# A change to a kernel

A Trainium2 kernel in raw Bass. Each change is traced through the code before it is run; then its result is given, and at the end why.

## The inputs

From the reference program:

~~~python
kernel_name = 'mk_xattn_ffn_d2_seqx_r4_55fe3f'
~~~

The reference program's inputs, by name, type and shape:

~~~text
x: float32 [4, 1024, 256]
ctx_1024: float32 [4, 64, 256]
mask_Bx1xSxS2_ik0: int32 [4, 1, 1024, 64]
L0_xattn_Wq: float32 [256, 256]
L0_xattn_bq: float32 [256]
L0_xattn_Wk: float32 [256, 256]
L0_xattn_bk: float32 [256]
L0_xattn_Wv: float32 [256, 256]
L0_xattn_bv: float32 [256]
L0_xattn_Wo: float32 [256, 256]
L0_xattn_bo: float32 [256]
L0_ffn_q_w: float32 [256, 256]
L0_ffn_k_w: float32 [256, 256]
L0_ffn_v_w: float32 [256, 256]
L0_ffn_out_w: float32 [256, 256]
L0_ffn_gate_w: float32 [256, 256]
L0_ffn_gate_b: float32 [256]
L0_ffn_scale_w: float32 [16, 16]
L0_ffn_n1_g: float32 [256]
L0_ffn_n1_b: float32 [256]
L0_ffn_n2_g: float32 [256]
L0_ffn_n2_b: float32 [256]
L0_ffn_moe_gate_w: float32 [256, 8]
L0_ffn_moe_gate_b: float32 [8]
L0_ffn_w1: float32 [8, 256, 512]
L0_ffn_b1: float32 [8, 512]
L0_ffn_ln_g: float32 [8, 512]
L0_ffn_ln_b: float32 [8, 512]
L0_ffn_w2: float32 [8, 512, 256]
L0_ffn_b2: float32 [8, 256]
L0_ffn_res_scale: float32 [8]
L1_xattn_Wq: float32 [256, 256]
L1_xattn_bq: float32 [256]
L1_xattn_Wk: float32 [256, 256]
L1_xattn_bk: float32 [256]
L1_xattn_Wv: float32 [256, 256]
L1_xattn_bv: float32 [256]
L1_xattn_Wo: float32 [256, 256]
L1_xattn_bo: float32 [256]
L1_ffn_Wg: float32 [8, 256]
L1_ffn_W1: float32 [8, 512, 256]
L1_ffn_W2: float32 [8, 256, 512]
L1_ffn_W3: float32 [8, 512, 256]
~~~

## The kernel

This version passes the check below. Parts that the changes do not touch are left out, as marked.

~~~python
import concourse.bass as bass
from concourse import mybir
from contextlib import ExitStack
fp32 = mybir.dt.float32
bf16 = mybir.dt.bfloat16
i32 = mybir.dt.int32
u32 = mybir.dt.uint32
ALU = mybir.AluOpType
ACT = mybir.ActivationFunctionType
X = mybir.AxisListType.X
ds = bass.ds
P = 128
B, S, D = 4, 1024, 256
SC = 64
H = 16
DK = D // H
HALVES = D // P
TOKENS = B * S
TILES = TOKENS // P
CT = 4
CW = CT * P
CHUNKS = TOKENS // CW
HH = H // HALVES
# ... lines 24 to 26 left out
class Kit:
    def __init__(self, nc, ctx, prefix):
        self.nc, self.ctx, self.prefix = nc, ctx, prefix
# ... lines 30 to 36 left out
            def _(pool):
                first = 0
                for i, number in enumerate(self.numbers):
                    if i + 1 == len(self.numbers) or self.numbers[i + 1] != number + 1:
                        pool.sem_clear(range(self.numbers[first], number + 1))
                        first = i + 1
    def sb(self, name, shape, dt=fp32):
        return self.ctx.enter_context(self.nc.sbuf_tensor(self.prefix + name, shape, dt))
    def ps(self, name, shape):
        return self.ctx.enter_context(self.nc.psum_tensor(self.prefix + name, shape, fp32))
    def sem(self, name):
        semaphore = self.ctx.enter_context(self.nc.semaphore(self.prefix + name))
        self.numbers.append(semaphore.num)
        return semaphore
def bc(ap, axis, shape):
    return ap.unsqueeze(axis).broadcast_to(shape)
# ... lines 53 to 57 left out
class Context:
    def __init__(self, kit, w):
        self.w, self.loaded, self.issued = w, kit.sem("loaded"), False
        self.x_rest_loaded = None
        self.wts = kit.sb("wts", [P, 4, HALVES, D])
        self.ctxT = kit.sb("ctxT", [P, HALVES, B, 2, SC])
        self.bqk, self.bv, self.bo = kit.sb("bqk", [P, 2, HALVES]), kit.sb("bv", [P, D]), kit.sb("bo", [P, D])
    def issue(self, sp):
        w = self.w
        loads = [(self.wts[:], w["wts"].rearrange("f (k p) n -> p f k n", p=P))]
        loads += [(self.ctxT[:, k, :, twice, :], w["ctxT"][k * P:(k + 1) * P]) for twice in range(2) for k in range(HALVES)]
        loads += [(self.bqk[:], w["bqk"]), (self.bv[:], w["bv"].partition_broadcast(P)),
                  (self.bo[:], w["bo"].partition_broadcast(P))]
# ... lines 71 to 77 stand in the diff
    with ExitStack() as ctx:
        kit = Kit(nc, ctx, name + "_")
        sb, ps, sem = kit.sb, kit.ps, kit.sem
        kblk = sb("kblk", [P, B, HALVES, HH, SC])
        vblk = sb("vblk", [P, B, H // 2, 2, DK])
        if masked:
# ... lines 84 to 86 left out
            fillT = sb("fillT", [P, TOKENS], bf16)
            identrep = sb("identrep", [P, HH, SC], bf16)
        kbias = sb("kbias", [P, HALVES, HH])
        stats, mv = sb("stats", [P, 2, CT, 6]), sb("mv", [P, 2, CT, 2])
# ... lines 91 to 97 stand in the diff
        pT = sb("pT", [P, H // 2, CW])
# ... lines 99 to 104 stand in the diff
        mask_loaded, filled, identb_made, kbias_made = sem("mask_loaded"), sem("filled"), sem("identb_made"), sem("kbias_made")
        k_psum, kblk_made, v_psum, v_cleared, v_made = sem("k_psum"), sem("kblk_made"), sem("v_psum"), sem("v_cleared"), sem("v_made")
        v_banks = [cols[:, 2 + b // 2, b % 2 * D:(b % 2 + 1) * D] for b in range(B)]
        stats_done, ln_stats, var_done, rstd_ready = sem("stats_done"), sem("ln_stats"), sem("var_done"), sem("rstd_ready")
        xn_ready, xnT_psum, xnT_ready = sem("xn_ready"), sem("xnT_psum"), sem("xnT_ready")
        q_psum, qT_ready, bo_added = sem("q_psum"), sem("qT_ready"), sem("bo_added")
        rows_ready, max_done, mT_psum, mT_ready = sem("rows_ready"), sem("max_done"), sem("mT_psum"), sem("mT_ready")
        cols_ready, exp_ready, shapes_made, max_copied = sem("cols_ready"), sem("exp_ready"), sem("shapes_made"), sem("max_copied")
# ... lines 113 to 122 stand in the diff
                    sp.dma_start(mask_i[:], mask.rearrange("(t p) k -> p t k", p=P)).then_inc(mask_loaded, 16)
            @block.vector
            def _(dve):
                def place_values():
                    dve.wait_ge(v_cleared, 1)
                    for b in range(B):
                        dve.wait_ge(v_psum, 2 * (b // 2) + 2)
                        for a in range(2):
                            part = slice(SC * a, SC * (a + 1))
# ... lines 132 to 134 left out
                def place_key_bias():
                    dve.wait_ge(context.loaded, context.count)
                    nc.vector.tensor_tensor(kbias[:], bc(bqk[:, 1], 2, [P, HALVES, HH]), bc(headmask[:], 1, [P, HALVES, HH]),
                                            ALU.mult).then_inc(kbias_made, 1)
                def place_fill():
                    if masked:
                        nc.vector.tensor_copy(identb[:], ident[:]).then_inc(identb_made, 1)
                        for r in range(2):
                            part = slice(SC * r, SC * (r + 1))
                            nc.vector.tensor_copy(identrep[part], bc(ident[part, part], 1, [SC, HH, SC])).then_inc(identb_made, 1)
                        dve.wait_ge(mask_loaded, 16)
                        nc.vector.tensor_scalar(fill2[:, :, 0], mask_i[:], 0.0, FILL, ALU.is_equal, ALU.mult).then_inc(filled, 1)
                def moments(c):
# ... lines 148 to 158 left out
                def normalize_x(c):
# ... lines 160 to 178 left out
                def invert(c):
                    dve.wait_ge(den_psum, c + 1)
                    if c >= 1:
                        dve.wait_ge(spread_psum, c)
                    nc.vector.reciprocal(rden[:], front[:, 0, 0:P]).then_inc(rden_ready, 1)
                def normalize_o(c):
# ... lines 185 to 187 left out
                    nc.vector.tensor_tensor(split(oS[:]), split(oS[:]), front[:].rearrange("p r (h x) -> p h r x", h=HALVES),
                                            ALU.mult).then_inc(oT_ready, 1)
                def add_residual(c):
                    dve.wait_ge(bo_added, c + 1)
                    for bank in range(2):
                        dve.wait_ge(y_psum, 2 * c + bank + 1)
                        xs = x_sb[:, ds(CT * c + 2 * bank, 2), :]
                        nc.vector.tensor_tensor(xs, front[:, bank].rearrange("p (t d) -> p t d", t=2), xs,
                                                ALU.add).then_inc(y_added, 1)
                def attend(c):
                    if c >= 1:
                        invert(c - 1)
                    if c + 1 < CHUNKS:
                        maximum(c + 1, 0)
                    if c >= 1:
                        normalize_o(c - 1)
                    for t in (1, 2):
                        if c + 1 < CHUNKS:
                            maximum(c + 1, t)
                    if c >= 1:
# ... lines 208 to 226 stand in the diff
                normalize_o(CHUNKS - 1)
                add_residual(CHUNKS - 1)
            @block.gpsimd
            def _(pool):
                def make_rstd(c):
                    par = c % 2
                    pool.wait_ge(ln_stats, CT * (c + 1))
                    nc.gpsimd.tensor_tensor(var[:, par], mv[:, par, :, 1], eps_pow[:, 0], ALU.add).then_inc(var_done, 1)
                    pool.wait_ge(var_done, c + 1)
                    if c >= 2:
                        pool.wait_ge(xn_ready, CT * (c - 1))
                    nc.gpsimd.tensor_tensor(rstd[:, par], var[:, par], eps_pow[:, 1], ALU.pow).then_inc(rstd_ready, 1)
                def add_output_bias(c):
                    pool.wait_ge(xn_ready, CT * (c + 1))
                    xs = x_sb[:, CT * c:CT * (c + 1)]
                    nc.gpsimd.tensor_tensor(xs, xs, bc(bo[:], 1, [P, CT, D]), ALU.add).then_inc(bo_added, 1)
                def make_selector():
                    nc.gpsimd.memset(sel[:], 0.0).then_inc(shapes_made, 1)
                    for g in range(4):
                        pool.wait_ge(shapes_made, g + 1)
                        nc.gpsimd.affine_select(out=sel[:], in_=sel[:], compare_op=ALU.not_equal, fill=-1.0,
                                                base=-(32 * g + HH * (g // 2) + 2 * (g % 2)),
                                                pattern=[[-4, HALVES], [-1, 2], [0, SC]], channel_multiplier=1).then_inc(shapes_made, 1)
                def make_shares():
                    nc.gpsimd.memset(share[:], 0.0).then_inc(shapes_made, 1)
                    for a in range(2):
                        pool.wait_ge(shapes_made, 6 + a)
                        part = share[SC * a:SC * (a + 1)].rearrange("p j (b h) -> p j b h", b=2)
                        nc.gpsimd.affine_select(out=part, in_=part, compare_op=ALU.not_equal, fill=1.0, base=-a,
                                                pattern=[[-2, H // 2], [0, 2], [1, H]], channel_multiplier=0).then_inc(shapes_made, 1)
                    pool.wait_ge(shapes_made, 8)
                def make_spread():
                    nc.gpsimd.memset(spread[:], 0.0).then_inc(shapes_made, 1)
                    for r in range(2):
                        for j in range(2):
                            pool.wait_ge(shapes_made, 9 + 2 * r + j)
                            nc.gpsimd.affine_select(out=spread[:, j], in_=spread[:, j], compare_op=ALU.not_equal, fill=1.0,
# ... lines 264 to 271 stand in the diff
                        pool.wait_ge(shapes_made, 5)
                    if c == 3:
                        make_shares()
                    if c == 4:
                        make_spread()
                pool.wait_ge(context.loaded, context.count)
# ... lines 278 to 280 left out
            def _(act):
                def evacuate_xnT(c):
                    act.wait_ge(xnT_psum, c + 1)
                    if c >= 2:
                        act.wait_ge(q_psum, 2 * (c - 1))
# ... lines 286 to 292 stand in the diff
                    nc.scalar.activation(spread_out, cols[:, half, 0:B * SC].rearrange("p (b k) -> p b k", b=B), ACT.Identity,
                                         bias=kbias[:, half, h:h + 1], scale=headmask[:, h:h + 1]).then_inc(kblk_made, 1)
                def evacuate_fillT(c):
                    act.wait_ge(fill_psum, c + 1)
                    nc.scalar.activation(fillT[:, CW * c:CW * (c + 1)], cols[:, c % 4], ACT.Copy).then_inc(fillT_ready, 1)
                def exponential(c, half):
# ... lines 299 to 302 left out
                    for part in range(2):
                        nc.scalar.activation(pT[:, 4 * half + 2 * part:4 * half + 2 * part + 2], cols[:, 2 * part:2 * part + 2],
                                             ACT.Exp, scale=SCALE).then_inc(exp_ready, 1)
# ... lines 306 to 309 left out
                        act.wait_ge(o_psum, HALVES * c + half + 1)
                        nc.scalar.activation(oS[:, half], front[:, half], ACT.Copy).then_inc(oS_ready, 1)
                def evacuate_mT(c):
                    act.wait_ge(mT_psum, c + 1)
# ... lines 314 to 323 stand in the diff
                        evacuate_qT(c, half)
                    if c < 4:
                        act.wait_ge(k_psum, HALVES)
                        for n in range(4 * c, 4 * (c + 1)):
                            place_keys(n // HH, n % HH)
# ... lines 329 to 342 left out
            def _(pe):
                def transpose_xn(c):
                    pe.wait_ge(xn_ready, CT * (c + 1))
# ... lines 346 to 351 left out
                    last.then_inc(xnT_psum, 1)
                def project_q(c):
                    pe.wait_ge(xnT_ready, c + 1)
                    for half in range(HALVES):
                        if c >= 1:
                            pe.wait_ge(qT_ready, 2 * c + half - 1)
# ... lines 358 to 367 left out
                def scores(c, t):
# ... lines 369 to 371 left out
                    tokens = slice(n * P, (n + 1) * P)
                    if masked:
                        pe.wait_ge(fillT_ready, c + 1)
                        for r in range(2):
                            part = slice(SC * r, SC * (r + 1))
                            nc.tensor.matmul(rows[:, r], fillT[part, tokens], identrep[part], start=True, stop=False)
# ... lines 378 to 384 stand in the diff
                def transpose_max(c):
                    pe.wait_ge(max_copied, CT * (c + 1))
                    if c >= 1:
                        pe.wait_ge(exp_ready, 4 * c)
                    elif masked:
                        pe.wait_ge(fillT_ready, CHUNKS)
                    for t in range(CT):
                        last = nc.tensor.matmul(cols[:, 0, t * P:(t + 1) * P], mxr[c % 2][:, t], ident[:],
                                                start=True, stop=True)
                    last.then_inc(mT_psum, 1)
                def weights_of(c, half):
# ... lines 396 to 399 left out
                    tokens = slice(c * CW, (c + 1) * CW)
                    if masked:
                        for g in (0, 2, 1, 3):
                            part = slice(SC * (g // 2), SC * (g // 2 + 1))
# ... lines 404 to 410 stand in the diff
                        last = nc.tensor.matmul(cols[:, g], sel[part, half], mT[part], start=False, stop=True)
                    last.then_inc(cols_ready, 1)
                def weigh_values(c):
                    if c >= 1:
# ... lines 415 to 428 left out
                def spread_inverses(c):
                    pe.wait_ge(oS_ready, 2 * (c + 1))
                    pe.wait_ge(rden_ready, c + 1)
                    for half in range(HALVES):
                        for j in range(2):
                            for r in range(2):
                                part = slice(SC * r, SC * (r + 1))
# ... lines 436 to 467 left out
                pe.wait_ge(context.loaded, context.count)
                for half in range(HALVES):
                    for k in range(HALVES):
                        last = nc.tensor.matmul(cols[:, half, 0:B * SC], wts[:, 1, k, half * P:(half + 1) * P],
                                                ctxT[:, k, :, 0, :], start=(k == 0), stop=(k == HALVES - 1))
                    last.then_inc(k_psum, 1)
                for b in range(B):
                    for k in range(HALVES):
# ... lines 476 to 486 stand in the diff
                pe.wait_ge(shapes_made, 13)
                if masked:
                    pe.wait_ge(identb_made, 3)
# ... lines 490 to 497 stand in the diff
                denominators(CHUNKS - 1)
                spread_inverses(CHUNKS - 1)
                project_out(CHUNKS - 1)
# ... lines 501 to 509 left out
def self_attention(nc, x_sb, src_sb, attn, ident, eps_pow, w, q_parts, k_parts, v_dram, m_dram):
# ... lines 511 to 519 left out
    LOW, HIGH = slice(0, PAIRED), slice(PAIRED, GH)
# ... lines 521 to 541 left out
        proj, kit = Kit(nc, ctx, "sp_"), Kit(nc, ctx, "sa_")
        sb, ps, sem = kit.sb, kit.ps, kit.sem
# ... lines 544 to 548 left out
        qT, th, qrest, krest = halves(e[1], 0), halves(e[1], 1), halves(e[2], 0), halves(e[2], 1)
        swcol = proj.sb("swcol", [P, HALVES])
        swblk = proj.sb("swblk", [P, HALVES, P])
        stats, mv = proj.sb("stats", [P, CT, 6]), proj.sb("mv", [P, CT, 2])
        var, rstd = proj.sb("var", [P, CT]), proj.sb("rstd", [P, CT])
# ... lines 554 to 571 left out
        loaded, vt_ones, blk_made = proj.sem("loaded"), proj.sem("vt_ones"), proj.sem("blk_made")
        stats_done, ln_stats, var_done, rstd_ready = (proj.sem("stats_done"), proj.sem("ln_stats"), proj.sem("var_done"),
                                                      proj.sem("rstd_ready"))
        xn_ready, xnT_psum, srcT_ready = proj.sem("xn_ready"), proj.sem("xnT_psum"), proj.sem("srcT_ready")
        v_psum, v_ready, q_psum, k_psum, z_psum = (proj.sem("v_psum"), proj.sem("v_ready"), proj.sem("q_psum"),
                                                   proj.sem("k_psum"), proj.sem("z_psum"))
        qT_ready, th_ready, q_scaled = proj.sem("qT_ready"), proj.sem("th_ready"), proj.sem("q_scaled")
# ... lines 579 to 684 left out
                def make_rstd(c):
                    pool.wait_ge(ln_stats, CT * (c + 1))
                    nc.gpsimd.tensor_tensor(var[:], mv[:, :, 1], eps_pow[:, 0], ALU.add).then_inc(var_done, 1)
                    pool.wait_ge(var_done, c + 1)
                    if c >= 1:
                        pool.wait_ge(xn_ready, CT * c)
                    nc.gpsimd.tensor_tensor(rstd[:], var[:], eps_pow[:, 1], ALU.pow).then_inc(rstd_ready, 1)
                    pool.wait_ge(rstd_ready, c + 1)
# ... lines 693 to 761 left out
                def maximum(a, k):
                    head, t, half, use = k // (2 * CT), k // 2 % CT, k % 2, a_use(a, k)
                    dve.wait_ge(a_filled, use + 1)
                    nc.vector.tensor_reduce(mhalf[a % 2][:, half, head:head + PAIRED + 1:PAIRED, t], aps[a_slot(use)][:], axis=X,
                                            op=ALU.max).then_inc(a_used, 1)
# ... lines 767 to 789 left out
                def normalize_x(c):
                    dve.wait_ge(rstd_ready, c + 1)
                    dve.wait_ge(ln_stats, CT * (c + 1))
                    for t in range(CT):
                        nc.vector.tensor_scalar(src_sb[:, CT * c + t], x_sb[:, CT * c + t], mv[:, t, 0:1], rstd[:, t:t + 1],
                                                ALU.subtract, ALU.mult).then_inc(xn_ready, 1)
# ... lines 796 to 1087 left out
REGION = TOKENS + P
MT = TILES + E8 - 1
# ... lines 1090 to 1093 left out
        kit = Kit(nc, ctx, "ao_")
        src_sb, ident = src_rows[:, :, 0:D], k["ident"]
        mark, before, slot_i, tile_expert, tile_row = (routing[n] for n in ("mark", "before", "slot_i", "tile_expert", "tile_row"))
        TABLE, CONSTANTS = E8 + 1, 6
        sb, ps, sem = kit.sb, kit.ps, kit.sem
# ... lines 1099 to 1110 left out
        expert, shift = sb("expert", [1, MT]), sb("shift", [1, MT])
# ... lines 1112 to 1115 left out
        stats, mv = ([sb(f"{n}{i}", [P, CT, k]) for i in range(2)] for n, k in (("stats", 6), ("mv", 2)))
        var, rstd = ([sb(f"{n}{i}", [P, CT]) for i in range(2)] for n in ("var", "rstd"))
# ... lines 1118 to 1120 left out
        gate_loaded, loaded, cleared = sem("gate_loaded"), sem("loaded"), sem("cleared")
# ... lines 1122 to 1125 left out
        stats_done, ln_stats, var_done, rstd_ready = sem("stats_done"), sem("ln_stats"), sem("var_done"), sem("rstd_ready")
# ... lines 1127 to 1170 left out
                def invert(c):
                    par = c % 2
                    pool.wait_ge(ln_stats, CT * (c + 1))
                    if c >= 2:
                        pool.wait_ge(yn_ready, CT * (c - 1))
                    nc.gpsimd.tensor_tensor(var[par][:], mv[par][:, :, 1], eps_pow[:, 0], ALU.add).then_inc(var_done, 1)
                    pool.wait_ge(var_done, c + 1)
                    nc.gpsimd.tensor_tensor(rstd[par][:], var[par][:], eps_pow[:, 1], ALU.pow).then_inc(rstd_ready, 1)
# ... lines 1179 to 1414 left out
def expert_tiles(nc, ident, eps_pow, w, ew, tile_expert, tile_row, gathered_in, moe_out, y_stored):
    U, AHEAD, LOADED, KEPT = 4, 3, 6, len(y_stored)
    with ExitStack() as ctx:
        kit = Kit(nc, ctx, "ex_")
        sb, ps, sem = kit.sb, kit.ps, kit.sem
# ... lines 1420 to 1425 left out
        stats, mv = sb("stats", [P, 2, 6]), sb("mv", [P, 2, 2])
        var, rstd = sb("var", [P, 2]), sb("rstd", [P, 2])
# ... lines 1428 to 1433 left out
        xT_psum, xT_ready, h_psum, hb_ready, stats_done, ln_stats = (sem("xT_psum"), sem("xT_ready"), sem("h_psum"),
                                                                     sem("hb_ready"), sem("stats_done"), sem("ln_stats"))
        token_kept = sem("token_kept")
        var_done, rstd_ready, hn_ready = sem("var_done"), sem("rstd_ready"), sem("hn_ready")
# ... lines 1438 to 1444 left out
        with nc.Block() as block:
# ... lines 1446 to 1543 left out
                def finish(k, j):
                    e = expert(dve, k)
                    dve.wait_ge(y_psum, k + 1)
                    dve.wait_ge(xb_ready, k + 3)
                    nc.vector.scalar_tensor_tensor(out=xb[k % KEPT][:], in0=yps[j % 2][:, 0:D], scalar=ew["rs"][:, ds(e, 1)],
                                                   in1=xb[k % KEPT][:], op0=ALU.mult, op1=ALU.add).then_inc(y_ready, 1)
# ... lines 1550 to 1568 left out
            def _(pool):
                def make_rstd(k, j):
                    par = slice(j % 2, j % 2 + 1)
                    pool.wait_ge(ln_stats, k + 1)
                    nc.gpsimd.tensor_tensor(var[:, par], mv[:, j % 2, 1:2], eps_pow[:, 0, 0:1], ALU.add).then_inc(var_done, 1)
                    pool.wait_ge(var_done, k + 1)
                    nc.gpsimd.tensor_tensor(rstd[:, par], var[:, par], eps_pow[:, 1, 0:1], ALU.pow).then_inc(rstd_ready, 1)
# ... lines 1576 to 1591 left out
                def scatter(k, j):
                    pool.wait_ge(y_ready, k + 3)
                    pool.indirect_dma_start(out=moe_out, out_offset=bass.IndirectOffsetOnAxis(ap=token[k % KEPT][:, 0:1], axis=0),
# ... lines 1595 to 1598 left out
                add_b2(0, 0, 0)
                for k in range(AHEAD):
                    make_rstd(k, k)
# ... lines 1602 to 1700 stand in the diff
                trif=sb("trif", [P, P]), tri=sb("tri", [P, P], bf16), ones=sb("ones", [P, P], bf16))
def make_constants(nc, kit, k, load):
    made = kit.sem("constants_made")
    with nc.Block() as block:
        @block.sync
        def _(sp):
            load(sp)
# ... lines 1708 to 1735 left out
        context.x_rest_loaded = rest_loaded
# ... lines 1737 to 1740 left out
def self_attention_moe(nc, kit, x_sb, k, w, make_next_context, next_layer):
# ... lines 1742 to 1745 left out
    gathered_in = nc.dram_tensor("expert_in", (E8 * REGION + (E8 - 1) * P, ROW), fp32, kind="Internal").ap()
    moe_out = nc.dram_tensor("moe_out", (TOKENS + (2 * E8 - 1) * P, D), fp32, kind="Internal").ap()
    ident, eps_pow = k["ident"], k["eps_pow"]
    w = dict(w, headmask=k["headmask"])
    with ExitStack() as ctx:
        own = Kit(nc, ctx, "sm_")
        src_rows = own.sb("src", [P, TILES, ROW])
        src_sb = src_rows[:, :, 0:D]
        wsum = own.sb("wsum", [P, TILES])
        with ExitStack() as ctx2:
# ... lines 1756 to 1761 left out
            routing = dict(mark=sb("mark", [P, TILES, E8], bf16), before=sb("before", [P, TILES + 1, E8], bf16),
                           slot_i=sb("slot_i", [P, TILES], i32),
                           tile_expert=sb("tile_expert", [1, MT], i32), tile_row=sb("tile_row", [1, MT], i32),
                           scattered=kit.sem("tokens_scattered"))
            y_stored = [kit.sem(f"rows_stored{i}") for i in range(6)]
# ... lines 1767 to 1770 left out
            def issue(sp, loads, semaphore):
                for dst, source in loads:
                    sp.dma_start(dst, source).then_inc(semaphore, 16)
                return 16 * len(loads)
            def load_vectors(sp):
                ew["b_count"] = issue(sp, [(ew["b1"][:].rearrange("p e f -> p (e f)"), w["b1"].partition_broadcast(P)),
                                          (ew["b2"][:].rearrange("p e f -> p (e f)"), w["b2"].partition_broadcast(P)),
                                          (ew["g"][:], w["ln_g"]), (ew["bt"][:], w["ln_b"]),
                                          (ew["rs"][:], w["res_scale"].partition_broadcast(P))], ew["b_loaded"])
            def load_w1(sp):
                ew["w_count"] = issue(sp, [(ew["w1"][:, half], w["w1"][:, half * P:(half + 1) * P, :].rearrange("e p f -> p e f"))
                                          for half in range(HALVES)], ew["w_loaded"])
            def load_w2(sp, f):
                ew["w_count"] += issue(sp, [(ew["w2"][:, f], w["w2"][:, f * P:(f + 1) * P, :].rearrange("e p d -> p e d"))],
                                       ew["w_loaded"])
# ... lines 1786 to 1794 stand in the diff
def token_scores(nc, x_sb, ident, eps_pow, w, sc, sc_rows, xn_dram, out):
    with ExitStack() as ctx:
        kit = Kit(nc, ctx, "ts_")
        sb, ps, sem = kit.sb, kit.ps, kit.sem
        turnstile = sem("turnstile")
        wg = sb("wg", [P, HALVES, E8])
        stats, mv = [sb(f"stats{i}", [P, CT, 6]) for i in range(2)], [sb(f"mv{i}", [P, CT, 2]) for i in range(2)]
        var, rstd = sb("var", [P, 2, CT]), sb("rstd", [P, 2, CT])
        xn = [sb(f"xn{i}", [P, CT, D]) for i in range(2)]
# ... lines 1804 to 1808 left out
        loaded, x_stored = sem("loaded"), sem("x_stored")
        xn_stored, spread = [sem(f"xn_stored{i}") for i in range(2)], sem("spread")
        stats_done, ln_stats, var_done, rstd_ready = sem("stats_done"), sem("ln_stats"), sem("var_done"), sem("rstd_ready")
        xn_ready, xnT_psum, xnT_ready, s_psum, s_ready = (sem("xn_ready"), sem("xnT_psum"), sem("xnT_ready"), sem("s_psum"),
# ... lines 1813 to 1817 left out
        with nc.Block() as block:
            @block.sync
            def _(sp):
                sp.dma_start(wg[:], w["Wg"].rearrange("(k p) e -> p k e", p=P)).then_inc(loaded, 16)
                sp.dma_start(out.rearrange("(t p) d -> p t d", p=P), x_sb[:]).then_inc(x_stored, 16)
# ... lines 1823 to 1841 left out
                def moments(c, par):
                    if later(c, 2):
                        dve.wait_ge(xn_ready, CT * (c - 1))
                    for t in range(CT):
                        nc.vector.bn_stats(stats[par][:, t], x_sb[:, ds(CT * c + t, 1), :]).then_inc(stats_done, 1)
                    passed(dve, stats_done, CT * (c + 1), turnstile)
                    for t in range(CT):
                        nc.vector.bn_aggr(mv[par][:, t], stats[par][:, t]).then_inc(ln_stats, 1)
# ... lines 1850 to 1863 left out
            def _(pool):
                def body(i, par, c, more):
                    pool.wait_ge(ln_stats, CT * (c + 1))
                    nc.gpsimd.tensor_tensor(var[:, par], mv[par][:, :, 1], eps_pow[:, 0], ALU.add).then_inc(var_done, 1)
                    pool.wait_ge(var_done, c + 1)
                    nc.gpsimd.tensor_tensor(rstd[:, par], var[:, par], eps_pow[:, 1], ALU.pow).then_inc(rstd_ready, 1)
                turns(pool, body)
# ... lines 1871 to 1911 left out
def choose_tokens(nc, k, sc, sc_rows, idx, wt, load_experts, gather):
    STEPS, TRIED, EARLY = 15, 3, 3
    LOW, HIGH = 32, CAP // 32
    with ExitStack() as ctx:
        kit = Kit(nc, ctx, "ct_")
        sb, sem = kit.sb, kit.sem
# ... lines 1918 to 1920 left out
        digits, shift, tries = (sb(n, [P, STEPS, TRIED], i32) for n in ("digits", "shift", "tries"))
        lane, same = sb("lane", [P, P], i32), sb("same", [P, P], bf16)
        trineg, mask, onesf = sb("trineg", [P, P], bf16), sb("mask", [P, 2 * E8, TILES]), sb("onesf", [P, P])
# ... lines 1924 to 1943 left out
        step, made, lane_made, same_ready = sem("step"), sem("made"), sem("lane_made"), sem("same_ready")
# ... lines 1945 to 1952 left out
            def _(sp):
                load_experts(sp)
# ... lines 1955 to 2144 left out
        kit = Kit(nc, ctx, "sw_")
        sb, ps, sem = kit.sb, kit.ps, kit.sem
# ... lines 2147 to 2163 left out
            def _(sp):
                for e in range(E8 - 3):
                    sp.wait_ge(y_psum, CAPT * (e + 1))
                    load(sp, e + 3, e % 3)
# ... lines 2168 to 2298 left out
def decoder(nc, a, out):
    with ExitStack() as ctx:
        kit = Kit(nc, ctx, "x_")
        x_sb = kit.sb("x", [P, TILES, D])
        of = lambda layer: {name[len(layer):]: ap for name, ap in a.items() if name.startswith(layer)}
        k = allocate_constants(kit)
        context = lambda layer, ctx: Context(Kit(nc, ctx, f"c{layer}_"), dict(of(f"L{layer}_xattn_"), ctxT=a["ctxT"]))
        with ExitStack() as ctx2:
            first = context(0, ctx2)
# ... lines 2308 to 2314 stand in the diff
    import concourse.bacc as bacc
    from concourse.bass_utils import run_bass_kernel_spmd
    def take(name):
        return np.asarray(inputs[name])
    def columns(v):
        return v.reshape(2, 128).T
    arrays = {"x": take("x").reshape(4096, 256), "ctxT": take("ctx_1024").transpose(2, 0, 1),
              "mask": take("mask_Bx1xSxS2_ik0").reshape(4096, 64)}
# ... lines 2323 to 2351 left out
~~~

## The check

Each version is built for the chip and then run in the instruction-level simulator with its race detector on. The run must end, and the outputs must be finite and agree with the reference within bounds. A version can fail by a data race, a semaphore race, a deadlock, NaN or inf, wrong values, a read of memory that it has not written, or a refusal by the build. The simulator fills memory that was never written with NaN and refuses most reads of bytes that still belong to an earlier tile.

## Change 1, to the kernel above

~~~diff
--- before.py
+++ after.py
@@ -71,7 +71,7 @@
         for dst, source in loads:
             sp.dma_start(dst, source).then_inc(self.loaded, 16)
         self.issued, self.count = True, 16 * len(loads)
-def cross_attention(nc, x_sb, k_, context, mask, name):
+def cross_attention(nc, x_sb, k_, context, mask, name, combine=None):
     ident, eps_pow, headmask = k_["ident"], k_["eps_pow"], k_["headmask"]
     masked, rest_loaded = mask is not None, context.x_rest_loaded
     wts, ctxT, bqk, bv, bo = context.wts, context.ctxT, context.bqk, context.bv, context.bo
@@ -91,7 +91,7 @@
         var, rstd = sb("var", [P, 2, CT]), sb("rstd", [P, 2, CT])
         xn = sb("xn", [P, 2, CT, D])
         xnT = [sb(f"xnT{i}", [P, HALVES, CW]) for i in range(2)]
-        qT = sb("qT", [P, HALVES, TOKENS])
+        qT = sb("qT", [P, CHUNKS, HALVES, CW])
         sel = sb("sel", [P, HALVES, 2, SC])
         mx, mxr = sb("mx", [P, CT, H]), [sb(f"mxr{i}", [P, CT, HH, H]) for i in range(2)]
         mT = sb("mT", [P, CW])
@@ -99,6 +99,17 @@
         share, spread = sb("share", [P, H // 2, 2 * H]), sb("spread", [P, 2, HALVES, HH, DK])
         oS = sb("oS", [P, HALVES, CW])
         rden = sb("rden", [P, P])
+        if combine:
+            src_sb, wsum, moe_out, n2_g = combine
+            n2g, shift, xshift = sb("n2g", [P, D]), sb("shift", [P, 2, CT]), sb("xshift", [P, 2, CT])
+            zstats, zmv = sb("zstats", [P, 2, CT, 6]), sb("zmv", [P, 2, CT, 2])
+            zvar, zrstd = sb("zvar", [P, 2, CT]), sb("zrstd", [P, 2, CT])
+            yg = [qT[:, c].rearrange("p h (a d) -> p (h a) d", d=D) for c in range(CHUNKS)]
+            z = [pT[:, 2 * i:2 * i + 2].rearrange("p j (a d) -> p (j a) d", d=D) for i in range(4)]
+            g_loaded, y_loaded = sem("g_loaded"), [sem(f"y_loaded{c}") for c in range(CHUNKS)]
+            z_ready, zstats_done, z_stats = sem("z_ready"), sem("zstats_done"), sem("z_stats")
+            zvar_done, zrstd_ready, shift_ready = sem("zvar_done"), sem("zrstd_ready"), sem("shift_ready")
+            zn_ready, zg_ready, x_done, xshift_ready = sem("zn_ready"), sem("zg_ready"), sem("x_done"), sem("xshift_ready")
         front = ps("front", [P, HALVES, CW])
         rows = ps("rows", [P, HALVES, CW])
         cols = ps("cols", [P, 4, CW])
@@ -113,10 +124,17 @@
         o_psum, oS_ready, den_psum, rden_ready = sem("o_psum"), sem("oS_ready"), sem("den_psum"), sem("rden_ready")
         spread_psum, oT_ready = sem("spread_psum"), sem("oT_ready")
         y_psum, y_added, fill_psum, fillT_ready = sem("y_psum"), sem("y_added"), sem("fill_psum"), sem("fillT_ready")
-        q_banks = [rows[:, half] for half in range(HALVES)]
+        q_banks = [(cols if combine else rows)[:, half] for half in range(HALVES)]
         with nc.Block() as block:
             @block.sync
             def _(sp):
+                if combine:
+                    for c in range(CHUNKS):
+                        sp.dma_start(yg[c], moe_out[CW * c:CW * (c + 1)].rearrange("(t p) d -> p t d", p=P)).then_inc(y_loaded[c], 16)
+                        if c == 1:
+                            sp.dma_start(n2g[:], n2_g.partition_broadcast(P)).then_inc(g_loaded, 16)
+                        if c == 2:
+                            context.issue(sp)
                 if not context.issued:
                     context.issue(sp)
                 if masked:
@@ -208,19 +226,76 @@
                         add_residual(c - 1)
                     if c + 1 < CHUNKS:
                         maximum(c + 1, 3)
-                moments(0)
-                moments(1)
-                place_key_bias()
-                for c in range(CHUNKS):
-                    normalize_x(c)
-                    if c == 0:
-                        place_values()
-                    if c + 2 < CHUNKS:
-                        moments(c + 2)
-                    if c == 1:
-                        place_fill()
-                for t in range(CT):
-                    maximum(0, t)
+                def weighted_sum(c):
+                    par = c % 2
+                    dve.wait_ge(y_loaded[c], 16)
+                    for t in range(CT):
+                        nc.vector.scalar_tensor_tensor(out=z[c % 4][:, t], in0=yg[c][:, t], scalar=wsum[:, CT * c + t:CT * c + t + 1],
+                                                       in1=src_sb[:, CT * c + t], op0=ALU.mult, op1=ALU.add).then_inc(z_ready, 1)
+                    for t in range(CT):
+                        dve.wait_ge(z_ready, CT * c + t + 1)
+                        nc.vector.bn_stats(zstats[:, par, t], z[c % 4][:, t]).then_inc(zstats_done, 1)
+                    if c >= 2:
+                        dve.wait_ge(zvar_done, c - 1)
+                    for t in range(CT):
+                        dve.wait_ge(zstats_done, CT * c + t + 1)
+                        nc.vector.bn_aggr(zmv[:, par, t], zstats[:, par, t]).then_inc(z_stats, 1)
+                def make_shift(c):
+                    par = c % 2
+                    dve.wait_ge(zrstd_ready, c + 1)
+                    dve.wait_ge(z_stats, CT * (c + 1))
+                    if c >= 2:
+                        dve.wait_ge(zn_ready, CT * (c - 1))
+                    nc.vector.scalar_tensor_tensor(out=shift[:, par], in0=zmv[:, par, :, 0], scalar=-1.0, in1=zrstd[:, par],
+                                                   op0=ALU.mult, op1=ALU.mult).then_inc(shift_ready, 1)
+                    dve.wait_ge(shift_ready, c + 1)
+                def add_experts(c):
+                    xs = x_sb[:, CT * c:CT * (c + 1), :]
+                    dve.wait_ge(zg_ready, c + 1)
+                    nc.vector.tensor_tensor(xs, xs, z[c % 4], ALU.add).then_inc(x_done, 1)
+                    dve.wait_ge(x_done, c + 1)
+                def make_x_shift(c):
+                    par = c % 2
+                    dve.wait_ge(rstd_ready, c + 1)
+                    dve.wait_ge(ln_stats, CT * (c + 1))
+                    if c >= 2:
+                        dve.wait_ge(xn_ready, CT * (c - 1))
+                    nc.vector.scalar_tensor_tensor(out=xshift[:, par], in0=mv[:, par, :, 0], scalar=-1.0, in1=rstd[:, par],
+                                                   op0=ALU.mult, op1=ALU.mult).then_inc(xshift_ready, 1)
+                    dve.wait_ge(xshift_ready, c + 1)
+                if combine:
+                    weighted_sum(0)
+                    weighted_sum(1)
+                    for step in range(CHUNKS + 2):
+                        if step < CHUNKS:
+                            make_shift(step)
+                        if step + 2 < CHUNKS:
+                            weighted_sum(step + 2)
+                        if 1 <= step <= CHUNKS:
+                            add_experts(step - 1)
+                            moments(step - 1)
+                        if step >= 2:
+                            make_x_shift(step - 2)
+                        if step == 2:
+                            place_key_bias()
+                        if step == 4:
+                            place_values()
+                        if step >= 6:
+                            maximum(0, step - 6)
+                else:
+                    moments(0)
+                    moments(1)
+                    place_key_bias()
+                    for c in range(CHUNKS):
+                        normalize_x(c)
+                        if c == 0:
+                            place_values()
+                        if c + 2 < CHUNKS:
+                            moments(c + 2)
+                        if c == 1:
+                            place_fill()
+                    for t in range(CT):
+                        maximum(0, t)
                 for c in range(CHUNKS):
                     attend(c)
                 invert(CHUNKS - 1)
@@ -264,8 +339,37 @@
                                                     base=-(SC * r + 32 * j), pattern=[[-HH, HALVES], [-1, HH], [0, DK]],
                                                     channel_multiplier=1).then_inc(shapes_made, 1)
                     pool.wait_ge(shapes_made, 13)
+                def invert(c):
+                    par = c % 2
+                    pool.wait_ge(z_stats, CT * (c + 1))
+                    nc.gpsimd.tensor_tensor(zvar[:, par], zmv[:, par, :, 1], eps_pow[:, 0], ALU.add).then_inc(zvar_done, 1)
+                    pool.wait_ge(zvar_done, c + 1)
+                    if c >= 2:
+                        pool.wait_ge(zn_ready, CT * (c - 1))
+                    nc.gpsimd.tensor_tensor(zrstd[:, par], zvar[:, par], eps_pow[:, 1], ALU.pow).then_inc(zrstd_ready, 1)
+                    pool.wait_ge(zrstd_ready, c + 1)
+                def scale(c):
+                    pool.wait_ge(zn_ready, CT * (c + 1))
+                    nc.gpsimd.tensor_tensor(z[c % 4], z[c % 4], bc(n2g[:], 1, [P, CT, D]), ALU.mult).then_inc(zg_ready, 1)
+                    pool.wait_ge(zg_ready, c + 1)
                 nc.gpsimd.memset(vblk[:], 0.0).then_inc(v_cleared, 1)
-                for c in range(CHUNKS):
+                if combine:
+                    pool.wait_ge(v_cleared, 1)
+                    make_selector()
+                    pool.wait_ge(shapes_made, 5)
+                    invert(0)
+                    pool.wait_ge(g_loaded, 16)
+                    for step in range(CHUNKS + 1):
+                        if step + 1 < CHUNKS:
+                            invert(step + 1)
+                        if step < CHUNKS:
+                            scale(step)
+                        if step >= 1:
+                            make_rstd(step - 1)
+                            pool.wait_ge(rstd_ready, step)
+                    make_shares()
+                    make_spread()
+                for c in range(0 if combine else CHUNKS):
                     make_rstd(c)
                     if c == 2:
                         make_selector()
@@ -286,7 +390,7 @@
                     nc.scalar.activation(xnT[c % 2][:], front[:], ACT.Copy).then_inc(xnT_ready, 1)
                 def evacuate_qT(c, half):
                     act.wait_ge(q_psum, 2 * c + half + 1)
-                    nc.scalar.activation(qT[:, half, CW * c:CW * (c + 1)], q_banks[half], ACT.Identity,
+                    nc.scalar.activation(qT[:, c, half], q_banks[half], ACT.Identity,
                                          bias=bqk[:, 0, half:half + 1]).then_inc(qT_ready, 1)
                 def place_keys(half, h):
                     spread_out = kblk[:, :, half, h]
@@ -314,10 +418,47 @@
                     if c >= 1:
                         act.wait_ge(cols_ready, HALVES * c)
                     nc.scalar.activation(mT[:], cols[:, 0], ACT.Copy).then_inc(mT_ready, 1)
-                evacuate_xnT(0)
-                act.wait_ge(context.loaded, context.count)
-                act.wait_ge(kbias_made, 1)
-                for c in range(CHUNKS):
+                def normalize_z(c):
+                    par = c % 2
+                    act.wait_ge(shift_ready, c + 1)
+                    act.wait_ge(zrstd_ready, c + 1)
+                    act.wait_ge(z_ready, CT * (c + 1))
+                    for t in range(CT):
+                        nc.scalar.activation(z[c % 4][:, t], z[c % 4][:, t], ACT.Identity, bias=shift[:, par, t:t + 1],
+                                             scale=zrstd[:, par, t:t + 1]).then_inc(zn_ready, 1)
+                def normalize_rows(c):
+                    par = c % 2
+                    act.wait_ge(xshift_ready, c + 1)
+                    act.wait_ge(rstd_ready, c + 1)
+                    act.wait_ge(x_done, c + 1)
+                    if c >= 2:
+                        act.wait_ge(xnT_psum, c - 1)
+                    for t in range(CT):
+                        nc.scalar.activation(xn[:, par, t], x_sb[:, CT * c + t], ACT.Identity, bias=xshift[:, par, t:t + 1],
+                                             scale=rstd[:, par, t:t + 1]).then_inc(xn_ready, 1)
+                if combine:
+                    for step in range(CHUNKS + 4):
+                        if step < CHUNKS:
+                            normalize_z(step)
+                        if step == 2:
+                            act.wait_ge(kbias_made, 1)
+                        if 2 <= step < 4:
+                            act.wait_ge(k_psum, step - 1)
+                            for h in range(HH):
+                                place_keys(step - 2, h)
+                        if 3 <= step < CHUNKS + 3:
+                            evacuate_xnT(step - 3)
+                        if 2 <= step < CHUNKS + 2:
+                            normalize_rows(step - 2)
+                        if step >= 4:
+                            for half in range(HALVES):
+                                evacuate_qT(step - 4, half)
+                    act.wait_ge(x_done, CHUNKS)
+                else:
+                    evacuate_xnT(0)
+                    act.wait_ge(context.loaded, context.count)
+                    act.wait_ge(kbias_made, 1)
+                for c in range(0 if combine else CHUNKS):
                     if c + 1 < CHUNKS:
                         evacuate_xnT(c + 1)
                     for half in range(HALVES):
@@ -378,7 +519,7 @@
                     for half in range(HALVES):
                         for r in range(2):
                             part = slice(SC * r, SC * (r + 1))
-                            last = nc.tensor.matmul(rows[:, r, half * D:(half + 1) * D], qT[part, half, tokens],
+                            last = nc.tensor.matmul(rows[:, r, half * D:(half + 1) * D], qT[part, c, half, t * P:(t + 1) * P],
                                                     kblk[part, c // 2, half, CT * r:CT * (r + 1)],
                                                     start=not masked, stop=(not masked or half == 1))
                     last.then_inc(rows_ready, 1)
@@ -404,7 +545,7 @@
                             nc.tensor.matmul(cols[:, g], identrep[part, 0:2], fillT[part, tokens], start=True, stop=False)
                     for g in range(4):
                         part = slice(32 * g, 32 * (g + 1))
-                        nc.tensor.matmul(cols[:, g], kblk[part, c // 2, half, 2 * g:2 * g + 2], qT[part, half, tokens],
+                        nc.tensor.matmul(cols[:, g], kblk[part, c // 2, half, 2 * g:2 * g + 2], qT[part, c, half],
                                          start=not masked, stop=False)
                     for g in range(4):
                         part = slice(32 * g, 32 * (g + 1))
@@ -476,11 +617,21 @@
                         last = nc.tensor.matmul(v_banks[b], ctxT[:, k, b, :, :], wts[:, 2, k, :], start=(k == 0),
                                                 stop=(k == HALVES - 1))
                     last.then_inc(v_psum, 1)
-                transpose_xn(0)
-                for c in range(CHUNKS):
-                    if c + 1 < CHUNKS:
-                        transpose_xn(c + 1)
-                    project_q(c)
+                if combine:
+                    for c in range(CHUNKS):
+                        transpose_xn(c)
+                        if c == 0:
+                            pe.wait_ge(kblk_made, H)
+                        project_q(c)
+                        if c >= CHUNKS - CT:
+                            pe.wait_ge(qT_ready, HALVES)
+                            scores(0, c - (CHUNKS - CT))
+                else:
+                    transpose_xn(0)
+                    for c in range(CHUNKS):
+                        if c + 1 < CHUNKS:
+                            transpose_xn(c + 1)
+                        project_q(c)
                 pe.wait_ge(qT_ready, 2 * CHUNKS)
                 pe.wait_ge(kblk_made, H)
                 pe.wait_ge(v_made, 2 * B)
@@ -490,8 +641,9 @@
                     pe.wait_ge(filled, 2)
                     for c in range(CHUNKS):
                         transpose_fill(c)
-                for t in range(CT):
-                    scores(0, t)
+                if not combine:
+                    for t in range(CT):
+                        scores(0, t)
                 for c in range(CHUNKS):
                     attend(c)
                 weigh_values(CHUNKS - 1)
@@ -1602,99 +1754,6 @@
                 turns(pool, body)
                 for k in range(MT - 2, MT):
                     scatter(k, k % U)
-def combine_experts(nc, x_sb, src_sb, eps_pow, w, wsum, moe_out, load_next):
-    BUFFERS = 4
-    with ExitStack() as ctx:
-        kit = Kit(nc, ctx, "co_")
-        sb, sem = kit.sb, kit.sem
-        n2g = sb("n2g", [P, D])
-        yg = sb("yg", [P, TILES, D])
-        z = [sb(f"z{i}", [P, CT, D]) for i in range(BUFFERS)]
-        stats, mv = ([sb(f"{n}{i}", [P, CT, k]) for i in range(2)] for n, k in (("stats", 6), ("mv", 2)))
-        var, rstd, shift = ([sb(f"{n}{i}", [P, CT]) for i in range(2)] for n in ("var", "rstd", "shift"))
-        loaded, z_ready, stats_done, ln_stats = sem("loaded"), sem("z_ready"), sem("stats_done"), sem("ln_stats")
-        y_loaded = [sem(f"y_loaded{c}") for c in range(CHUNKS)]
-        var_done, rstd_ready, shift_ready = sem("var_done"), sem("rstd_ready"), sem("shift_ready")
-        zn_ready, zg_ready, x_done = sem("zn_ready"), sem("zg_ready"), sem("x_done")
-        with nc.Block() as block:
-            @block.sync
-            def _(sp):
-                for c in range(CHUNKS):
-                    sp.dma_start(yg[:, CT * c:CT * (c + 1)], moe_out[CW * c:CW * (c + 1)].rearrange("(t p) d -> p t d", p=P)
-                                 ).then_inc(y_loaded[c], 16)
-                    if c == 1:
-                        sp.dma_start(n2g[:], w["n2_g"].partition_broadcast(P)).then_inc(loaded, 16)
-                load_next(sp)
-            @block.gpsimd
-            def _(pool):
-                def invert(c):
-                    par = c % 2
-                    pool.wait_ge(ln_stats, CT * (c + 1))
-                    nc.gpsimd.tensor_tensor(var[par][:], mv[par][:, :, 1], eps_pow[:, 0], ALU.add).then_inc(var_done, 1)
-                    pool.wait_ge(var_done, c + 1)
-                    if c >= 2:
-                        pool.wait_ge(zn_ready, CT * (c - 1))
-                    nc.gpsimd.tensor_tensor(rstd[par][:], var[par][:], eps_pow[:, 1], ALU.pow).then_inc(rstd_ready, 1)
-                def scale(c):
-                    zs = z[c % BUFFERS]
-                    pool.wait_ge(zn_ready, CT * (c + 1))
-                    nc.gpsimd.tensor_tensor(zs[:], zs[:], bc(n2g[:], 1, [P, CT, D]), ALU.mult).then_inc(zg_ready, 1)
-                invert(0)
-                pool.wait_ge(loaded, 16)
-                for c in range(CHUNKS):
-                    if c + 1 < CHUNKS:
-                        invert(c + 1)
-                    scale(c)
-            @block.scalar
-            def _(act):
-                for c in range(CHUNKS):
-                    zs, par = z[c % BUFFERS], c % 2
-                    act.wait_ge(shift_ready, c + 1)
-                    act.wait_ge(rstd_ready, c + 1)
-                    act.wait_ge(z_ready, CT * (c + 1))
-                    for t in range(CT):
-                        nc.scalar.activation(zs[:, t], zs[:, t], ACT.Identity, bias=shift[par][:, t:t + 1],
-                                             scale=rstd[par][:, t:t + 1]).then_inc(zn_ready, 1)
-            @block.vector
-            def _(dve):
-                def moments(c):
-                    zs, par = z[c % BUFFERS], c % 2
-                    dve.wait_ge(y_loaded[c], 16)
-                    for t in range(CT):
-                        nc.vector.scalar_tensor_tensor(out=zs[:, t], in0=yg[:, CT * c + t],
-                                                       scalar=wsum[:, CT * c + t:CT * c + t + 1], in1=src_sb[:, CT * c + t],
-                                                       op0=ALU.mult, op1=ALU.add).then_inc(z_ready, 1)
-                    for t in range(CT):
-                        dve.wait_ge(z_ready, CT * c + t + 1)
-                        nc.vector.bn_stats(stats[par][:, t], zs[:, t]).then_inc(stats_done, 1)
-                    if c >= 2:
-                        dve.wait_ge(var_done, c - 1)
-                    for t in range(CT):
-                        dve.wait_ge(stats_done, CT * c + t + 1)
-                        nc.vector.bn_aggr(mv[par][:, t], stats[par][:, t]).then_inc(ln_stats, 1)
-                def make_shift(c):
-                    par = c % 2
-                    dve.wait_ge(rstd_ready, c + 1)
-                    dve.wait_ge(ln_stats, CT * (c + 1))
-                    if c >= 2:
-                        dve.wait_ge(zn_ready, CT * (c - 1))
-                    nc.vector.scalar_tensor_tensor(out=shift[par][:], in0=mv[par][:, :, 0], scalar=-1.0, in1=rstd[par][:],
-                                                   op0=ALU.mult, op1=ALU.mult).then_inc(shift_ready, 1)
-                    dve.wait_ge(shift_ready, c + 1)
-                def finish(c):
-                    xs = x_sb[:, CT * c:CT * (c + 1), :]
-                    dve.wait_ge(zg_ready, c + 1)
-                    nc.vector.tensor_tensor(xs, xs, z[c % BUFFERS][:], ALU.add).then_inc(x_done, 1)
-                    dve.wait_ge(x_done, c + 1)
-                moments(0)
-                moments(1)
-                for c in range(CHUNKS):
-                    make_shift(c)
-                    if c + 2 < CHUNKS:
-                        moments(c + 2)
-                    if c >= 1:
-                        finish(c - 1)
-                finish(CHUNKS - 1)
 def allocate_constants(kit):
     sb = kit.sb
     return dict(ident=sb("ident", [P, P]), eps_pow=sb("eps_pow", [P, 2, CT]), headmask=sb("headmask", [P, HH]),
@@ -1786,9 +1845,7 @@
             attention_out(nc, src_rows, attn, k, eps_pow, w, logits, top, topi, routing, wsum, gathered_in, load_vectors, load_w1,
                           load_w2)
             expert_tiles(nc, ident, eps_pow, w, ew, routing["tile_expert"], routing["tile_row"], gathered_in, moe_out, y_stored)
-        next_context = make_next_context(ctx)
-        combine_experts(nc, x_sb, src_sb, eps_pow, w, wsum, moe_out, next_context.issue)
-        next_layer(next_context)
+        next_layer(make_next_context(ctx), (src_sb, wsum, moe_out, w["n2_g"]))
 CAP = TOKENS // E8
 CAPT = CAP // P
 NV = 5
@@ -2308,7 +2365,7 @@
             make_constants(nc, kit, k, lambda sp: load_inputs(sp, kit, x_sb, a["x"], first))
             cross_attention(nc, x_sb, k, first, a["mask"], "xa0")
         self_attention_moe(nc, kit, x_sb, k, of("L0_ffn_"), lambda ctx2: context(1, ctx2),
-                           lambda second: cross_attention(nc, x_sb, k, second, None, "xa1"))
+                           lambda second, combine: cross_attention(nc, x_sb, k, second, None, "xa1", combine))
         token_choice_moe(nc, x_sb, k, of("L1_ffn_"), out)
 def kernel(**inputs):
     import numpy as np
~~~

### Trace

1. Hunks in diff order.
- Signature gains `combine`. `qT` goes from `[P, HALVES, TOKENS]` to `[P, CHUNKS, HALVES, CW]`.
- The `if combine:` block adds `n2g`, `shift`, `xshift`, `zstats`, `zmv`, `zvar`, `zrstd`, views `yg` over `qT` and `z` over `pT`, and semaphores.
- `q_banks` becomes `cols` banks 0 and 1 under combine. SP loads `yg`, `n2g` and the context.
- DVE gets `weighted_sum`, `make_shift`, `add_experts`, `make_x_shift` and a step loop holding `maximum(0, step - 6)`.
- Pool gets `invert`, `scale` and a step loop. ACT gets `normalize_z`, `normalize_rows` and a step loop.
- `qT` indices change in `evacuate_qT`, `scores` and `weights_of`. PE gets a combined loop with `scores(0, ...)` inside.
- `combine_experts` is removed; `next_layer` receives the tuple.

2. Shapes. `TOKENS` = 4096, `CW` = 512, so `CHUNKS` = 8. `qT` holds 8*2*512 = 4096... per partition 8192 floats, the same as 2*4096. `yg[c]` is 2*512 = 1024 floats seen as [4, 256], matching the DMA source of 512 rows by 256. `z[i]` takes two of the eight `pT` rows, also 1024 floats, four buffers. The new persistent tensors are `n2g` (1 KiB) and a few tiny ones, while `yg` and `z` of the removed block disappear; no space sum is made here.

3. Does `evacuate_qT(c)` overwrite `yg[c]` too early? It waits `q_psum`, which follows `xnT_ready`, `xn_ready` and so `normalize_rows(c)`, which waits `x_done` c+1. That follows `zg_ready`, `zn_ready` and the `z_ready` counts of `weighted_sum(c)`, the reader of `yg[c]`. The chain orders it.

4. Is `z[c % 4]` reused safely? At DVE step s, `weighted_sum(s + 2)` writes the buffer of chunk s-2. `add_experts(s - 2)` ran at step s-1 and ended with `dve.wait_ge(x_done, c + 1)`, after Pool's `scale` and ACT's writes. `pT` is first written as `pT` by `exponential`, behind ACT's `act.wait_ge(x_done, CHUNKS)`. Both reuses are ordered.

5. Do `q` and keys meet in `cols`? Key products fill banks 0 and 1; `pe.wait_ge(kblk_made, H)` precedes `project_q(0)`, so all sixteen key placements have read them. Values use banks 2 and 3. `scores` uses `rows`, which q no longer touches, so the banks are kept apart.

6. Do the four loops progress? First trips. ACT step 0 runs `normalize_z(0)` needing `shift_ready` 1, from DVE step 0, which needs Pool's `invert(0)` and `weighted_sum(0)`. DVE step 1 waits `zg_ready` 1 from Pool step 0's `scale(0)`, after ACT step 0. DVE step 2 does `make_x_shift(0)`, needing `make_rstd(0)` at Pool step 1, which needs `moments(0)` at DVE step 1. ACT step 2 needs `kbias_made`, from the end of DVE step 2, then places keys 0 to 7 and runs `normalize_rows(0)`. ACT step 3 starts with `normalize_z(3)`, whose shift is first in DVE step 3. These proceed.

7. Middle trips. In ACT step s the order is `normalize_z(s)`, `evacuate_xnT(s - 3)`, `normalize_rows(s - 2)`, `evacuate_qT(s - 4)`. So `xnT_ready` reaches c+1 in ACT step c+3, and this comes after `normalize_z(c + 3)`. On DVE, `shift_ready` reaches s+1 at the head of step s. At DVE step 5 nothing yet needs the scores. The loops advance up to DVE step 6.

8. DVE step 6. `make_shift(6)` raises `shift_ready` to 7; `weighted_sum` is skipped for chunk 8; `add_experts(5)`, `moments(5)` and `make_x_shift(4)` follow. Then `if step >= 6: maximum(0, step - 6)` issues `maximum(0, 0)`. Its body lies in the left-out lines; it reduces the `rows` scores, whose producer signals `last.then_inc(rows_ready, 1)`, so it must wait for the first `rows_ready`. When is that produced?

9. PE issues `scores(0, c - (CHUNKS - CT))` only when c >= 4, so `scores(0, 0)` stands at c = 4, behind `transpose_xn(4)` and `project_q(4)`. `project_q(4)` opens with `pe.wait_ge(xnT_ready, c + 1)`, that is 5. The fifth increment comes from `evacuate_xnT(4)`, in ACT step 7 by `evacuate_xnT(step - 3)`.

10. ACT step 7 starts with `normalize_z(7)`, as 7 < 8. Its first wait is `act.wait_ge(shift_ready, c + 1)`, value 8. `shift_ready` gets its eighth increment from `make_shift(7)`, which DVE issues at step 7, after `maximum(0, 0)` of step 6.

11. The cycle: DVE in `maximum(0, 0)` waits `rows_ready` 1; PE in `project_q(4)` waits `xnT_ready` 5; ACT in `normalize_z(7)` waits `shift_ready` 8; its increment sits behind the DVE wait. Could PE reach the scores otherwise? Beside the keys, `scores(0, 0)` needs only `qT_ready` 2, met in ACT step 4, but the PE stream places it after `project_q(4)`, and the wait blocks that stream. The page on PSUM in the Trainium skill describes ScalarE and VectorE queues as strict FIFO, so neither passes its wait. Pool cannot help: `zrstd` for chunk 7 is available, but only DVE makes the shift.

12. Remaining places. `scale` and `make_rstd` on Pool use SBUF operands only. `normalize_rows(c)` waits `xnT_psum` c-1 before reusing its `xn` half. `mv` of chunk c-2 is read by `make_x_shift(c - 2)`, which waits its own semaphore, one step before `moments(c)` rewrites it. `n2g` is written by SP and guarded by `g_loaded` 16. Nothing here fails earlier than the cycle.

13. Weighing. The aliasing and bank moves look ordered. The cycle of steps 8 to 11 uses fixed counts and in-order streams, so it closes on every schedule in the second cross attention. Its one unseen link is the wait in `maximum`, without which the read of `rows` would be unordered instead. The forecast is a deadlock with DVE, PE and ACT each waiting on the next.

Verdict before the run: it deadlocks (chance of passing: 4 in 100).

### Result

The version deadlocked.

~~~text
DeadlockException: Deadlock detected!
simulate(): machine quiescent with 8 timeline(s) still parked — deadlock:
  Core 0: ACT waits for DVE, DVE waits for PE, PE waits for ACT.
  Core 0: ACT is stuck at I-23616 (EventSemaphore, just before kernel.py:427): xa1_shift_ready (Sem110) is 7 and must be >= 8. DVE I-22986 (TensorScalarPtr, kernel.py:249) would add 1, but comes 3 instructions after I-22980, where DVE is stuck.
  Core 0: DVE is stuck at I-22980 (TensorReduce, kernel.py:193): xa1_rows_ready (Sem185) is 0 and must be >= 1. PE I-23904 (Matmult, kernel.py:522) would add 1, but comes 8 instructions after I-23894, where PE is stuck; 31 more instructions would add to it.
  Core 0: PE is stuck at I-23894 (EventSemaphore, just before kernel.py:500): xa1_xnT_ready (Sem189) is 4 and must be >= 5. ACT I-23623 (Activation, kernel.py:390) would add 1, but comes 6 instructions after I-23616, where ACT is stuck; 3 more instructions would add to it.
  Core 0: SP is stuck at I-24839 (EventSemaphore, just after kernel.py:133): barrier_Pool_Activation_PE_DVE_SP_release (Sem97) is 0 and must be >= 1. PL I-24842 (EventSemaphore, just before kernel.py:41) would add 4, but comes 35 instructions after I-23425, where PL is stuck; 10 more instructions would add to it.
  Core 0: PL is stuck at I-23425 (TensorTensor, kernel.py:353): xa1_zn_ready (Sem109) is 28 and must be >= 32. ACT I-23617 (Activation, kernel.py:427) would add 1, but comes 1 instruction after 
~~~

## Trying a fix

Steps 8 to 11 of the trace found this fault: DVE in `maximum(0, 0)` needs `xa1_rows_ready` 1, PE in `project_q(4)` needs `xa1_xnT_ready` 5, and ACT in `normalize_z(7)` needs `xa1_shift_ready` 8 but sees 7. The slip is `maximum(0, step - 6)` inside the DVE loop; the maxima must follow it.

~~~diff
--- before.py
+++ after.py
@@ -281,6 +281,6 @@
                         if step == 4:
                             place_values()
-                        if step >= 6:
-                            maximum(0, step - 6)
+                    for t in range(CT):
+                        maximum(0, t)
                 else:
                     moments(0)
~~~

DVE now issues `make_shift(7)`, `add_experts(7)` and `make_x_shift(7)` before any maximum. These need ACT only through `normalize_rows(5)` and nothing behind a score, so ACT can feed `project_q(4)`. Scores 1 to 3 likely wait for the previous maximum, as `rows` is filled whole; PE parks there only until DVE leaves its loop. No count or space changes. The remaining risk is a race in the aliases that the deadlock hid. Chance of passing: 85 in 100.

The patched version passed the check.

The pass confirms that the cycle is gone; the patched version was not run on a chip. The patch cures the fault and gives up placing chunk 0's maxima in the last DVE steps. "the maxima must follow it" is too strong: by the printed lines, `maximum(0, step - 7)` from step 7, with the fourth after the loop, would also break the cycle, but no run tested it. The try is false where it says that these calls need ACT only through `normalize_rows(5)`: `add_experts(7)` waits for `zg_ready` 8, which Pool's `scale(7)` raises only after `normalize_z(7)`. That call stands at the head of ACT's step 7 and needs no score, so the conclusion holds. The forecast's wait between scores is a guess at left-out lines.

## Why change 1 failed

The deciding rule is from the code: each stream stops at its wait, so no increment placed behind that wait can help to satisfy it. The skill page on PSUM calls ScalarE and VectorE queues strict FIFO, and PE's reordering only pulls weight loads ahead, so a chip would hang on these counts too (not run). Before the change, chunk 0's scores and maxima followed all projections, and the expert combine was a block of its own.

The trace in hindsight. The forecast was right, by the true cause, which steps 8 to 11 found. Step 2 is false where it says "8*2*512 = 4096": the product is 8192, as its next words say. The `rows_ready` wait in `maximum` was an inference, since its body is left out; the message settles it. Step 5 on the banks and the aliasing in steps 3 and 4 are consistent with the pass of the patched version, which leaves those lines as they were.

To carry over. When fused loops interleave producers and consumers across engines, write down, for each cross-engine wait, its step and the step that increments its semaphore; a wait must not depend, through any chain of engines, on an increment that stands later in the waiting engine's own stream. Here the wait stood in DVE's step 6 and the increment in its step 7.
